# A change to a kernel

A Trainium2 kernel in raw Bass. Each change is traced through the code before it is run; then its result is given, and at the end why.

## The inputs

From the reference program:

~~~python
kernel_name = 'mk_decoder_preln_d2_seqx_r8_c05b1f'
~~~

The reference program's inputs, by name, type and shape:

~~~text
x: float32 [4, 256, 256]
ctx_512: float32 [4, 256, 64]
L0_attn_log_decay: float32 [16]
L0_attn_Wq: float32 [256, 256]
L0_attn_Wk: float32 [256, 256]
L0_attn_Wv: float32 [256, 256]
L0_attn_Wo: float32 [256, 256]
L0_attn_Wg1: float32 [256, 16]
L0_attn_Wg2: float32 [16, 256]
L0_attn_norm_w: float32 [256]
L0_xattn_W: float32 [1, 128]
L0_xattn_b: float32 [1]
L0_ffn_gate_w: float32 [16, 256]
L0_ffn_w1: float32 [16, 352, 256]
L0_ffn_w2: float32 [16, 256, 176]
L0_ffn_shared_w1: float32 [704, 256]
L0_ffn_shared_w2: float32 [256, 352]
L1_attn_wq: float32 [256, 256]
L1_attn_wk: float32 [256, 256]
L1_attn_wv: float32 [256, 256]
L1_attn_wo: float32 [256, 256]
L1_xattn_Wq: float32 [2048, 256]
L1_xattn_w_kc_q: float32 [16, 128, 192]
L1_xattn_w_kc_kv: float32 [16, 128, 64]
L1_xattn_W_qr: float32 [16, 192, 64]
L1_xattn_W_kr: float32 [16, 64, 64]
L1_xattn_Wo: float32 [256, 2048]
L1_ffn_gate_w: float32 [16, 256]
L1_ffn_w13: float32 [16, 352, 256]
L1_ffn_w2: float32 [16, 256, 176]
L1_ffn_sw13: float32 [704, 256]
L1_ffn_sw2: float32 [256, 352]
~~~

## The kernel

This version passes the check below. Parts that the changes do not touch are left out, as marked.

~~~python
from contextlib import ExitStack
import numpy as np
import concourse.bass as bass
from concourse import mybir
F32 = mybir.dt.float32
F32R = mybir.dt.float32r
BF16 = mybir.dt.bfloat16
ALU = mybir.AluOpType
ACT = mybir.ActivationFunctionType
AX = mybir.AxisListType.X
P = 128
D = 256
NB, SEQ = 4, 256
TILES = NB * SEQ // P
KD = D // P
HEADS, HD = 16, 16
EPS = 1e-5
NEG = -1e30
HALF = 512
E, TOP_K, INNER, SHARED = 16, 6, 176, 352
CHUNKS = -(-(E * INNER + SHARED) // P)
PACK = 4 * 128 + 256 + 128
RING = 5
XH, XK, XQ, XR, XC = 16, 128, 192, 64, 64
GROUPS = XH // 4
LO = XQ // 2
def pack_layout():
    at, n = {}, 0
    for name, width in (("wq", 4 * D), ("kcq", 4 * XQ), ("qrT", 2 * 4 * LO), ("krT", 4 * XC), ("kckv", 4 * XC), ("woT", 4 * D)):
        at[name] = (n, n + width)
        n += width
    return at, n
XP, XPACK = pack_layout()
def cx_layout():
    at, n = {}, 0
    for name, width in (("cosq", 3 * 2 * SEQ), ("sinq", 3 * 2 * SEQ), ("coskv", SEQ), ("sinkv", SEQ), ("gmask", 6), ("slot2", 2)):
        at[name] = (n, n + width)
        n += width
    return at, n
CX, CX_W = cx_layout()
STAGES = 6
def const_layout():
    at, n = {}, 0
    for name, width in (("ident", 128), ("dist", SEQ), ("causal", SEQ), ("neg_qs", 128),
                        ("even", 1), ("odd", 1), ("even_s", 1), ("odd_s", 1), ("block_ones", 128), ("pick16", 128), ("ones", 128),
                        ("cos", SEQ), ("sin", SEQ)):
        at[name] = (n, n + width)
        n += width
    return at, n
CONST, CONST_W = const_layout()
def build(nc, d, out, stages):
    with ExitStack() as ctx:
        def sb(name, shape, dt=F32, c=ctx):
            return c.enter_context(nc.sbuf_tensor(name, shape, dt))
        def sem(name):
            return ctx.enter_context(nc.semaphore(name))
        ps = ctx.enter_context(nc.psum_tensor("ps", [P, 8, 512], F32))
        X = sb("X", [P, TILES, D])
# ... lines 59 to 67 left out
        def k(name):
            a, b = CONST[name]
            return cst[:, a:b]
# ... lines 71 to 85 left out
        with phase:
# ... lines 87 to 94 left out
            rrec = sb("rrec", [P, 2, 512], c=phase)
            on = sb("on", [P, 4, SEQ], c=phase)
            with ExitStack() as layer0:
                DT = sb("DT", [P, HEADS, SEQ], c=layer0)
# ... lines 99 to 107 left out
        with phase:
# ... lines 109 to 118 left out
            CT = sb("CT", [64, 2, HALF], F32R, c=phase)
# ... lines 120 to 134 left out
        with phase:
            Aw = sb("Aw", [P, GROUPS, KD, 2, 4 * LO], c=phase)
            Gm = sb("Gm", [P, GROUPS, 2, 4, 128], c=phase)
            MM = sb("MM", [P, GROUPS, 2, D], c=phase)
# ... lines 139 to 153 left out
        def kx(name):
            a, b = CX[name]
            return cx[:, a:b]
# ... lines 157 to 159 left out
        x_done = sem("x_done")
# ... lines 161 to 170 left out
        pe_o, og_ready, sq_ready, pe_ss, rms_ready, rec_ready, on_ready, pe_out = map(
            sem, ("pe_o", "og_ready", "sq_ready", "pe_ss", "rms_ready", "rec_ready", "on_ready", "pe_out"))
# ... lines 173 to 192 left out
        N_FV = 24
        HALVES = 2 * NB
        SLOTS = 6
        FIRST = (4, 4)
        TURN = (4, 3)
        def score_bank(l, n):
            return FIRST[l] + n % TURN[l]
        def value_bank(l, b, m):
            return m if l else 2 * (b % 2) + m
        def out_bank(l, b):
            return 7 if l else 2 * (b % 2) + 1
        UNITS = NB * GROUPS
        def blocks(eng):
            with eng.Fori(0, CHUNKS // RING - 1) as i:
                yield i, False
            yield CHUNKS // RING - 1, True
        @block.sync
        def _(sp):
# ... lines 211 to 224 left out
            for l in range(2):
# ... lines 226 to 228 left out
                W = d[f"ffn{l}"]
                sp.wait_ge(x_done, 8 * stage)
                sp.dma_start(gwr[:, :, :], d[f"gate{l}"]).then_inc(f_gw, 16)
                for c in range(RING):
# ... lines 233 to 238 left out
                if l == 0 and stages >= 5:
                    sp.wait_ge(x_done, 8 * 3)
                    for hg in range(2):
                        sp.dma_start(wx[:, hg, :], d["wx"][hg, :, :]).then_inc(wx_in[hg], 16)
                    sp.wait_ge(x_done, 8 * 4)
                    sp.dma_start(kvc[:, :, :, :], d["kvc"]).then_inc(kvc_in, 16)
                    sp.dma_start(cx[:, :], d["cx"]).then_inc(cx_in, 16)
# ... lines 246 to 249 left out
            for b in range(NB):
                sp.wait_ge(x_done, 8 * (stages - 1) + 2 * b + 2)
                sp.dma_start(of[:, 2 * b:2 * b + 2, :], X[:, 2 * b:2 * b + 2, :]).then_inc(out_done, 16)
            sp.wait_ge(out_done, 16 * NB)
        @block.vector
        def _(v):
            def norm(n, b):
                norm_statistics(n, b)
                normalise(n, b)
            def norm_statistics(n, b):
                for t in (2 * b, 2 * b + 1):
                    if n == 0:
                        v.wait_ge(x_loaded[b], 16)
                    else:
                        v.wait_ge(x_done, 8 * (n - 1) + t + 1)
                    v.bn_stats(stats[:, t, :], X[:, t, :]).then_inc(norm_stats, 1)
                for t in (2 * b, 2 * b + 1):
                    v.wait_ge(norm_stats, 8 * n + t + 1)
                    v.bn_aggr(mv[:, t, :], stats[:, t, :]).then_inc(norm_var, 1)
            def normalise(n, b):
                two = slice(2 * b, 2 * b + 2)
                v.wait_ge(norm_sd, NB * n + b + 1)
                v.reciprocal(rstd[:, two], sd[:, two]).then_inc(norm_rstd, 1)
                v.wait_ge(norm_rstd, NB * n + b + 1)
                for t in (2 * b, 2 * b + 1):
                    v.tensor_scalar(xn[:, t, :], X[:, t, :], mv[:, t, 0:1], rstd[:, t:t + 1],
                                    ALU.subtract, ALU.mult).then_inc(norm_done, 1)
            def flat(x):
                return x.rearrange("p m s -> p (m s)")
            def project0(b):
                v.wait_ge(sig_done, 3 * b + 1)
                v.tensor_tensor(flat(qT[:, b]), ps[:, 0, :], sg[:, 0, :], ALU.mult).then_inc(q_ready, 1)
                v.wait_ge(sig_done, 3 * b + 2)
                v.scalar_tensor_tensor(flat(kE[:, b]), ps[:, 1, :], k("even"), sg[:, 1, :], ALU.mult, ALU.mult).then_inc(k_ready, 1)
                v.scalar_tensor_tensor(flat(kO[:, b]), ps[:, 1, :], k("odd"), sg[:, 1, :], ALU.mult, ALU.mult).then_inc(k_ready, 1)
                v.wait_ge(sig_done, 3 * b + 3)
                if b == 0:
                    v.wait_ge(pad_ready, 1)
                for st in range(2):
                    v.tensor_tensor(vpad[:, 2 * b + st, :, 0:HD], ps[:, 2, 256 * st:256 * st + 256].rearrange("p (h e) -> p h e", h=HEADS),
                                    sg[:, 2, 256 * st:256 * st + 256].rearrange("p (h e) -> p h e", h=HEADS), ALU.mult).then_inc(v_ready, 1)
            def project1(b):
                for j, tab in enumerate(("cos", "sin", "cos", "sin")):
                    v.wait_ge(pe_f, 4 * b + j + 1)
                    if b >= 1:
                        v.wait_ge(q_ready if j < 2 else k_sum, 4 + b if j < 2 else b)
                    v.tensor_tensor(sg[:, j, :].rearrange("p (m s) -> p m s", m=2), ps[:, j, :].rearrange("p (m s) -> p m s", m=2),
                                    k(tab).unsqueeze(1).to_broadcast([P, 2, SEQ]), ALU.mult).then_inc(rope_done, 1)
            def recip(l, b, m):
                if l == 1:
                    v.wait_ge(pe_ss, HALVES + 2 * b + m + 1)
                    v.reciprocal(rrec[:, m, :], ps[:, m, :]).then_inc(rec_ready, 1)
            def scaled(l, b, m):
                v.wait_ge(rec_ready, HALVES * l + 2 * b + m + 1)
                if b >= 1:
                    v.wait_ge(pe_out, NB * l + b)
                for e in range(2):
                    c = slice(256 * e, 256 * e + 256)
                    if l == 0:
                        v.scalar_tensor_tensor(on[:, 2 * m + e, :], og[:, m, c], normw[:, 2 * m + e:2 * m + e + 1], rrec[:, m, c],
                                               ALU.mult, ALU.mult).then_inc(on_ready, 1)
                    else:
                        v.tensor_tensor(on[:, 2 * m + e, :], og[:, m, c], rrec[:, m, c], ALU.mult).then_inc(on_ready, 1)
            def add_out(l, b):
                v.wait_ge(pe_out, NB * l + b + 1)
                for t in range(2):
                    v.tensor_tensor(X[:, 2 * b + t, :], X[:, 2 * b + t, :], ps[:, out_bank(l, b), 256 * t:256 * t + 256], ALU.add).then_inc(x_done, 1)
            def decayed(u, j):
                n = SLOTS * u + j
                v.wait_ge(pe_s, n + 1)
                bank = ps[:, score_bank(0, n), :]
                if j < 4:
                    h = 8 * (j // 2) + 2 * (2 * (u % 2) + j % 2)
                    v.tensor_tensor(P0[:, u % 2, j, :, :], bank.rearrange("p (e q) -> p e q", e=2), DT[:, h:h + 2, :], ALU.mult).then_inc(p_done, 1)
                else:
                    h = 2 * (2 * (u % 2) + j - 4)
                    v.tensor_tensor(P1[:, u % 2, j - 4::2, :, :], bank.rearrange("p (m e q) -> p m e q", m=2, e=2),
                                    DT[:, :, 0:128].rearrange("p (m h) q -> p m h q", m=2)[:, :, h:h + 2, :], ALU.mult).then_inc(p_done, 1)
            def row_max(u, j):
                n = SLOTS * u + j
                v.wait_ge(pe_s, SLOTS * HALVES + n + 1)
                bank = ps[:, score_bank(1, n), :]
                if j < 2:
                    v.tensor_reduce(nm[:, u % 2, 0, j::2, :], bank.rearrange("p (m e s) -> p m e s", m=2, e=2), AX, ALU.max, negate=True).then_inc(max_done, 1)
                else:
                    v.tensor_reduce(nm[:, u % 2, 1, j - 2, :], bank.rearrange("p (e s) -> p e s", e=2), AX, ALU.max, negate=True).then_inc(max_done, 1)
            def copy_transposed(u, g):
                n = 4 * u + g
                v.wait_ge(pe_ta, n + 1)
                v.tensor_copy(P0[:, u % 2, g, :, :].rearrange("p e q -> p (e q)"), ps[:, 2 + n % 2, :]).then_inc(ta_copied, 1)
            def attention0():
# ... lines 341 to 343 left out
                for u in range(HALVES + 2):
                    b = u // 2 - 1
                    for j in range(SLOTS):
                        if u < HALVES:
                            decayed(u, j)
                        if b < 0:
                            continue
                        if u % 2 == 0 and j in (2, 3):
                            m = j - 2
                            v.wait_ge(pe_o, 2 * b + 2)
                            v.wait_ge(gate_ready, NB)
                            v.tensor_tensor(og[:, m, :], ps[:, value_bank(0, b, m), :], sgate[:, b, m, :], ALU.mult).then_inc(og_ready, 1)
                        if (u % 2, j) == (0, 5):
                            recip(0, b, 0)
                        if (u % 2, j) == (1, 0):
                            scaled(0, b, 0)
                        if (u % 2, j) == (1, 1):
                            recip(0, b, 1)
                        if (u % 2, j) == (1, 2):
                            scaled(0, b, 1)
                        if (u % 2, j) == (1, 5):
                            add_out(0, b)
                            norm_statistics(1, b)
                        if b >= 1 and (u % 2, j) == (0, 1):
                            normalise(1, b - 1)
                normalise(1, NB - 1)
            def attention1():
                for b in range(NB):
                    project1(b)
                for u in range(HALVES + 3):
                    for j in range(SLOTS):
                        if u < HALVES:
                            row_max(u, j)
                        if j < 4 and 1 <= u <= HALVES:
                            copy_transposed(u - 1, j)
                        b = (u - 3) // 2
                        if u >= 3 and u % 2:
                            if j in (1, 3):
                                recip(1, b, j // 2)
                            if j in (2, 4):
                                scaled(1, b, j // 2 - 1)
                        if u >= 4 and (u % 2, j) == (0, 0):
                            add_out(1, b)
                            norm_statistics(4, b)
                        if u >= 4 and (u % 2, j) == (0, 3):
                            normalise(4, b)
            def experts(l):
                for kk in range(KD):
                    for hf in range(2):
                        n = 2 * kk + hf
                        v.wait_ge(f_hi, 4 * l + n + 1)
                        v.tensor_tensor(xTl[:, kk, hf, :], ps[:, n, :], xTh[:, kk, hf, :].bitcast(F32), ALU.subtract).then_inc(f_lo, 1)
                v.wait_ge(f_gwh, l + 1)
                v.tensor_tensor(gwl[:, :, :], gwr[:, :, :], gwh[:, :, :].bitcast(F32), ALU.subtract).then_inc(f_gwl, 1)
                for c in range(2):
                    split_lo(l, c, c)
                v.wait_ge(f_lg, l + 1)
                lg = ps[:, 6, 0:TILES * E].rearrange("p (t e) -> p t e", t=TILES)
# ... lines 402 to 409 left out
                v.wait_ge(f_v, base + 4)
                v.reciprocal(den[:, 1, :], den[:, 0, :]).then_inc(f_v, 1)
                v.wait_ge(f_v, base + 5)
                v.tensor_tensor(prob[:, :, 0:E], ex[:, :, :], den[:, 1, :].unsqueeze(2).to_broadcast([P, TILES, E]), ALU.mult).then_inc(f_v, 1)
# ... lines 414 to 424 left out
                if l == 1:
# ... lines 426 to 428 left out
                    v.wait_ge(f_v, base + 26)
                    v.reciprocal(den[:, 1, :], den[:, 0, :]).then_inc(f_v, 1)
                    v.wait_ge(f_v, base + 27)
                    v.tensor_tensor(comb[:, :, 0:E], comb[:, :, 0:E], den[:, 1, :].unsqueeze(2).to_broadcast([P, TILES, E]), ALU.mult).then_inc(f_v, 1)
# ... lines 433 to 449 left out
                for t in range(TILES):
                    v.wait_ge(f_yt, 4 * l + t // 2 + 1)
                    v.tensor_tensor(X[:, t, :], X[:, t, :], ps[:, 7 - t // 2, 256 * (t % 2):256 * (t % 2) + 256], ALU.add).then_inc(x_done, 1)
                    if l == 0 and t % 2:
                        norm_statistics(3, t // 2)
# ... lines 455 to 458 left out
            def split_lo(l, c, slot):
                v.wait_ge(w_hi[l], c + 1)
                v.tensor_tensor(wlo[:, slot, :], raw[:, slot, 0:PACK - 128], whi[:, slot, 0:PACK - 128].bitcast(F32), ALU.subtract).then_inc(w_lo[l], 1)
            def cross():
                v.wait_ge(x_done, 8 * 4)
                v.memset(Gm[:, :, :, :, :], 0.0).then_inc(x_zero, 1)
                v.memset(nmq[:, :, :, :], 0.0).then_inc(x_zero, 1)
# ... lines 466 to 486 left out
                def rope(w, j):
                    n = 3 * w + j
                    v.wait_ge(x_q, n + 1)
                    if w >= 1:
                        v.wait_ge(x_qr, 2 * (n - 3) + 2)
                    v.tensor_tensor(r1[:, j, :], ps[:, n % 2, :], kx("cosq")[:, 512 * j:512 * j + 512], ALU.mult).then_inc(x_r, 1)
                    v.tensor_tensor(r2[:, j, :], ps[:, n % 2, :], kx("sinq")[:, 512 * j:512 * j + 512], ALU.mult).then_inc(x_r, 1)
                def row_max(w, n):
                    v.wait_ge(x_m, 4 * w + n + 1)
                    v.tensor_reduce(nmq[:, n // 2, n % 2, 0:2], ps[:, 3 + n % 2, :].rearrange("p (e s) -> p e s", e=2),
                                    AX, ALU.max, negate=True).then_inc(x_max, 1)
                def contexts(w):
                    for ab in range(2):
                        mine, other = slice(64 * ab, 64 * ab + 64), slice(64 - 64 * ab, 128 - 64 * ab)
                        v.wait_ge(x_c, 2 * w + ab + 1)
                        v.reciprocal(recx[mine, :], ps[other, 5 + ab, :]).then_inc(x_rec, 1)
                        v.wait_ge(x_rec, 2 * w + ab + 1)
                        if w >= 1:
                            v.wait_ge(x_o, w)
                        v.tensor_tensor(ctxS[mine, :, :].rearrange("p e s -> p (e s)"), ps[mine, 5 + ab, :], recx[mine, :], ALU.mult).then_inc(x_ctx, 1)
                def add_output(b):
                    v.wait_ge(x_o, GROUPS * (b + 1))
                    for t in range(2):
                        v.tensor_tensor(X[:, 2 * b + t, :], X[:, 2 * b + t, :], ps[:, 7, 256 * t:256 * t + 256], ALU.add).then_inc(x_done, 1)
                    norm_statistics(5, b)
                for j in range(3):
# ... lines 513 to 544 left out
            if stages >= 2:
                for t in range(TILES):
# ... lines 547 to 549 left out
                    v.wait_ge(norm_done, 8 + t + 1)
                    v.scalar_tensor_tensor(X[:, t, :], xn[:, t, :], 1.0 - 0.6, X[:, t, :], ALU.mult, ALU.add).then_inc(x_done, 1)
                    if t % 2:
                        norm_statistics(2, t // 2)
# ... lines 554 to 564 left out
        def _(a):
            def norm(n, b):
                if n == 0 and b == 0:
                    a.wait_ge(eps_ready, 1)
                a.wait_ge(norm_var, 8 * n + 2 * b + 2)
                a.activation(sd[:, 2 * b:2 * b + 2], mv[:, 2 * b:2 * b + 2, 1], ACT.Sqrt, bias=epsc[:, 0:1]).then_inc(norm_sd, 1)
            def decay(heads):
                for h in heads:
                    a.activation(DT[:, h, :], k("dist"), ACT.Exp, scale=ld_bc[:, h:h + 1]).then_inc(dt_exp, 1)
            def transposed_tokens(i, b):
                a.wait_ge(pe_xt, i + 1)
                a.activation(xT4[:, :, b, :], ps[:, 7, :].rearrange("p (k s) -> p k s", k=KD), ACT.Copy).then_inc(xt_ready, 1)
            def attention0():
# ... lines 578 to 594 left out
                for b in range(NB):
# ... lines 596 to 598 left out
                    for m in range(2):
                        a.wait_ge(pe_ss, 2 * b + m + 1)
                        a.activation(rms[:, m, :], ps[:, value_bank(0, b, m), :], ACT.Ln, bias=epsc[:, 0:1], scale=1.0 / HD).then_inc(rms_ready, 1)
                    for m in range(2):
                        a.wait_ge(rms_ready, 2 * b + m + 1)
                        a.activation(rrec[:, m, :], rms[:, m, :], ACT.Exp, scale=-0.5).then_inc(rec_ready, 1)
                    norm(1, b)
            def gate(b):
                a.wait_ge(pe_gate, b + 1)
                a.activation(sgate[:, b, :, :], ps[:, 5:7, :], ACT.Sigmoid).then_inc(gate_ready, 1)
            def attention1():
                transposed_tokens(NB, 0)
                for b in range(NB):
                    if b + 1 < NB:
                        transposed_tokens(NB + b + 1, b + 1)
                    if b == 0:
                        a.wait_ge(pad_ready, 3)
                    a.wait_ge(pe_v, NB + b + 1)
                    for st in range(2):
                        a.activation(vpad[:, 2 * b + st, :, 0:HD], ps[:, 6, 256 * st:256 * st + 256].rearrange("p (h e) -> p h e", h=HEADS),
                                     ACT.Copy).then_inc(v_ready, 1)
                for u in range(HALVES + 3):
                    for j in range(SLOTS):
                        if u < HALVES:
                            probabilities(u, j)
                        if j == 0 and u >= 3 and u % 2:
                            for m in range(2):
                                a.wait_ge(pe_o, HALVES + u - 1)
                                a.activation(og[:, m, :], ps[:, value_bank(1, 0, m), :], ACT.Copy).then_inc(og_ready, 1)
                        if j in (1, 3) and 1 <= u <= HALVES:
                            n = 2 * (u - 1) + j // 2
                            a.wait_ge(pe_tb, n + 1)
                            g = 2 * (j // 2)
                            a.activation(P1[:, (u - 1) % 2, g:g + 2, :, :].rearrange("p g e q -> p (g e q)"), ps[:, 7, :], ACT.Copy).then_inc(tb_copied, 1)
                        if u >= 4 and (u % 2, j) == (0, 2):
                            norm(4, (u - 4) // 2)
            def probabilities(u, j):
                n = SLOTS * u + j
                bank = ps[:, score_bank(1, n), :]
                a.wait_ge(max_done, n + 1)
                if j < 2:
                    heads = [(Q0[:, u % 2, 2 * m + j, e, :], bank[:, 256 * m + 128 * e:256 * m + 128 * e + 128], nm[:, u % 2, 0, 2 * m + j, e:e + 1])
                             for m in range(2) for e in range(2)]
                else:
                    heads = [(Q1[:, u % 2, j - 2, e, :], bank[:, 256 * e:256 * e + 256], nm[:, u % 2, 1, j - 2, e:e + 1]) for e in range(2)]
                for dst, src, neg_max in heads:
                    last = a.activation(dst, src, ACT.Exp, bias=neg_max)
                last.then_inc(p_done, 1)
            def split_hi(l, c, slot, turn):
                a.wait_ge(raw_in[l][slot], 16 * (turn + 1))
                a.activation(whi[:, slot, :], raw[:, slot, :], ACT.Copy).then_inc(w_hi[l], 1)
            def experts(l):
                for kk in range(KD):
                    for hf in range(2):
                        n = 2 * kk + hf
                        a.wait_ge(f_pe_xt, 4 * l + n + 1)
                        a.activation(xTh[:, kk, hf, :], ps[:, n, :], ACT.Copy).then_inc(f_hi, 1)
                a.wait_ge(f_gw, 16 * (l + 1))
                a.activation(gwh[:, :, :], gwr[:, :, :], ACT.Copy).then_inc(f_gwh, 1)
                for c in range(2):
                    split_hi(l, c, c, 0)
                for hf in range(2):
                    a.wait_ge(f_lgT, 2 * l + hf + 1)
                    a.activation(lgT[:, hf, :], ps[0:E, 4 + hf, :], ACT.Copy).then_inc(f_lgTs, 1)
                a.wait_ge(f_d, l + 1)
                a.activation(ex[:, :, :], lgs[:, :, :], ACT.Exp).then_inc(f_ex, 1)
                for hf in range(2):
                    a.wait_ge(f_combT, 2 * l + hf + 1)
                    a.wait_ge(f_ones, 2 * (l + 1))
                    a.activation(CT[0:17, hf, :], ps[0:17, 6 + hf, :], ACT.Copy).then_inc(f_cth, 1)
                for i, last in blocks(a):
                    for u in range(2 * RING):
                        n = i * (2 * RING) + u
                        c = i * RING + u // 2
                        a.wait_ge(s_g[l], n + 1)
                        a.activation(sl[:, u % 2, :], ps[:, 4, :], ACT.Silu).then_inc(s_silu[l], 1)
                        a.wait_ge(s_t3[l], n + 1)
                        a.activation(ahi[:, u % 2, :], h2[:, u % 2, :], ACT.Copy).then_inc(s_ahi[l], 1)
                        if u % 2 == 0 and not (last and u // 2 + 2 >= RING):
                            split_hi(l, c + 2, (u // 2 + 2) % RING, i + (u // 2 + 2) // RING)
                for mt in range(2):
                    for hf in range(2):
                        a.wait_ge(s_y[l], 2 * CHUNKS + 1)
                        a.activation(yS[:, mt, hf, :], ps[:, 2 * mt + hf, :], ACT.Copy).then_inc(f_ys, 1)
                if l == 0:
                    for b in range(NB):
                        norm(3, b)
            def cross():
                a.wait_ge(x_done, 8 * 4)
                for hg in range(GROUPS):
                    for jj in range(4):
# ... lines 690 to 728 left out
        def _(g):
# ... lines 730 to 733 left out
            def zero_fill(l):
                g.wait_ge(x_done, 8 * (2 + 3 * l))
                g.memset(CT[:, :, :].bitcast(F32), 0.0).then_inc(f_ones, 1)
                g.memset(zeros[:, :].bitcast(F32), 0.0).then_inc(f_ones, 1)
            if stages >= 3:
                zero_fill(0)
            if stages >= 4:
                g.wait_ge(x_done, 8 * 3)
                g.memset(vpad[:, :, :, :], 0.0).then_inc(pad_ready, 1)
                g.wait_ge(pad_ready, 2)
# ... lines 744 to 766 left out
        def _(pe):
            def mm(o, l, r, start, stop):
                return pe.matmul(o, l, r, start=start, stop=stop, skip_group_check=True)
            def transposed_tokens(l, b):
                i = NB * l + b
                pe.wait_ge(norm_done, 8 * 3 * l + 2 * b + 2)
                if b >= 1:
                    pe.wait_ge(xt_ready, i)
                for kk in range(KD):
                    for t in range(2):
                        last = pe.transpose(ps[:, 7, 256 * kk + 128 * t:256 * kk + 128 * t + 128], xn[:, 2 * b + t, 128 * kk:128 * kk + 128], ident)
                last.then_inc(pe_xt, 1)
            def features(l, bank, j, b):
                w = (wqkv0, wqkv1)[l]
                for m in range(2):
                    for kk in range(KD):
                        last = mm(ps[:, bank, 256 * m:256 * m + 256], w[:, j, kk, 128 * m:128 * m + 128], xT4[:, kk, b, :], kk == 0, kk == KD - 1)
                return last
            def tokens(l, bank, j, b):
                w = (wqkv0, wqkv1)[l]
                for st in range(2):
                    for kk in range(KD):
                        last = mm(ps[:, bank, 256 * st:256 * st + 256], xT4[:, kk, b, 128 * st:128 * st + 128], w[:, j, kk, :], kk == 0, kk == KD - 1)
                return last
            def gate(b):
                pe.wait_ge(g1_ready, b + 1)
                if b >= 1:
                    pe.wait_ge(gate_ready, b)
                for grp in range(4):
                    last = mm(ps[:, 5 + grp // 2, 256 * (grp % 2):256 * (grp % 2) + 256], wg2[:, grp, :], g1S[:, b, :], True, True)
                last.then_inc(pe_gate, 1)
            def mixed_values(l, u):
                b = u // 2
                for st in range(2):
                    for m in range(2):
                        for e in range(2):
                            for gi in range(2):
                                g = 2 * (u % 2) + gi
                                last = mm(ps[32 * g:32 * g + 32, value_bank(l, b, m), 256 * e + 128 * st:256 * e + 256], vpad[:, 2 * b + st, 8 * m + 2 * g + e, :],
                                          (P0 if st == 0 else P1)[:, u % 2, 2 * m + gi, e, :], st == 0 and e == 0, st == 1)
                last.then_inc(pe_o, 1)
            def output(l, b):
                pe.wait_ge(on_ready, 4 * (NB * l + b) + 4)
                for t in range(2):
                    for grp in range(4):
                        last = mm(ps[:, out_bank(l, b), 256 * t:256 * t + 256], on[:, grp, 128 * t:128 * t + 128], wo_gap[:, l, grp, :], grp == 0, grp == 3)
                last.then_inc(pe_out, 1)
# ... lines 814 to 828 left out
            def scores_by_query(u, j):
                n, b = SLOTS * u + j, u // 2
                if n >= TURN[1]:
                    pe.wait_ge(p_done, SLOTS * HALVES + n - TURN[1] + 1)
                bank = ps[:, score_bank(1, n), :]
                if j < 2:
                    mm(bank.rearrange("p (e s) -> p e s", e=4), identb[:, :], negqs[:, :].unsqueeze(1).to_broadcast([P, 4, 128]), True, False)
                else:
                    mm(bank.rearrange("p (e s) -> p e s", e=2)[:, :, 128:256], identb[:, :], negqs[:, :].unsqueeze(1).to_broadcast([P, 2, 128]), True, False)
                g = 2 * (u % 2) + j % 2
                r = slice(32 * g, 32 * g + 32)
                for m in ((0, 1) if j < 2 else (j // 2 - 1,)):
                    for e, kk in enumerate((kE, kO)):
                        if j < 2:
                            c = 256 * m + 128 * e
                            last = mm(bank[:, c:c + 128], qT[r, b, m, 0:128], kk[r, b, m, 0:128], False, True)
                        else:
                            last = mm(bank[:, 256 * e:256 * e + 256], qT[r, b, m, 128:256], kk[r, b, m, :], False, True)
                last.then_inc(pe_s, 1)
            def transpose_a(u, g):
                n, par = 4 * u + g, u % 2
                pe.wait_ge(p_done, SLOTS * (HALVES + u) + 3 + g)
                if n >= 2:
                    pe.wait_ge(ta_copied, n - 1)
                for e in range(2):
                    pe.transpose(ps[:, 2 + n % 2, 256 * e:256 * e + 128], Q0[:, par, g, e, :], ident)
                    last = pe.transpose(ps[:, 2 + n % 2, 256 * e + 128:256 * e + 256], Q1[:, par, g, e, 0:128], ident)
                last.then_inc(pe_ta, 1)
            def transpose_b(u, half):
                n, par = 2 * u + half, u % 2
                if n >= 1:
                    pe.wait_ge(tb_copied, n)
                if half == 0 and u >= 3 and u % 2:
                    pe.wait_ge(x_done, 8 * 3 + 2 * ((u - 3) // 2) + 2)
                for c in range(4):
                    last = pe.transpose(ps[:, 7, 128 * c:128 * c + 128], Q1[:, par, 2 * half + c // 2, c % 2, 128:256], ident)
                last.then_inc(pe_tb, 1)
            def attention0():
                pe.wait_ge(const_loaded, 16)
                transposed_tokens(0, 0)
                pe.wait_ge(w0_loaded, 16 * 5)
                for b in range(NB):
                    if b + 1 < NB:
                        transposed_tokens(0, b + 1)
                    pe.wait_ge(xt_ready, b + 1)
                    if b >= 1:
# ... lines 875 to 886 left out
                gate(NB - 1)
                for u in range(HALVES + 2):
                    for j in range(SLOTS):
                        if u < HALVES:
                            if j == 0 and u % 2 == 0:
                                pe.wait_ge(q_ready, u // 2 + 1)
# ... lines 893 to 895 left out
                            scores_by_key(u, j)
                        if j == 1 and 1 <= u <= HALVES:
                            w = u - 1
                            pe.wait_ge(v_ready, 2 * (w // 2) + 2)
                            if w == 0:
                                pe.wait_ge(k_ready, 2 * NB)
                            if w == 4:
                                pe.wait_ge(x_done, 2)
                            if w == 6:
                                pe.wait_ge(x_done, 4)
                            pe.wait_ge(p_done, SLOTS * w + 6)
                            mixed_values(0, w)
                        b = u // 2 - 1
                        if b >= 0 and (u % 2, j) == (0, 4):
                            for m in range(2):
                                pe.wait_ge(sq_ready, 2 * b + m + 1)
                                mm(ps[:, value_bank(0, b, m), :], k("block_ones"), sq[:, m, :], True, True).then_inc(pe_ss, 1)
                        if b >= 0 and (u % 2, j) == (1, 4):
                            output(0, b)
            def attention1():
                pe.wait_ge(w1_loaded, 16)
                transposed_tokens(1, 0)
                for b in range(NB):
                    if b + 1 < NB:
                        transposed_tokens(1, b + 1)
                    pe.wait_ge(xt_ready, NB + b + 1)
                    if b == 0:
                        pe.wait_ge(x_done, 8 * 2 + 4)
                    else:
                        pe.wait_ge(v_ready, 2 * (NB + b))
                    tokens(1, 6, 4, b).then_inc(pe_v, 1)
                    for j in range(4):
                        if b >= 1:
                            pe.wait_ge(rope_done, 4 * (b - 1) + j + 1)
                        features(1, j, j, b).then_inc(pe_f, 1)
                pe.wait_ge(setup_v, 2)
                for u in range(HALVES + 3):
                    for j in range(SLOTS):
                        if u < HALVES:
                            if j == 0 and u % 2 == 0:
                                pe.wait_ge(q_ready, NB + u // 2 + 1)
                                pe.wait_ge(k_ready, 2 * (NB + u // 2) + 2)
                            if u == 0 and j == 2:
                                pe.wait_ge(v_ready, 4 * NB)
                            if u == 0 and j == 0:
                                pe.wait_ge(x_done, 8 * 3)
                            scores_by_query(u, j)
                        if j < 4 and 1 <= u <= HALVES:
                            if u == 1 and j == 0:
                                pe.wait_ge(rope_done, 4 * NB)
                            transpose_a(u - 1, j)
                            if j % 2:
                                transpose_b(u - 1, j // 2)
                        b = (u - 3) // 2
                        if u >= 3 and u % 2 and j == 1:
                            for m in range(2):
                                pe.wait_ge(og_ready, HALVES + 2 * b + m + 1)
                                mm(ps[:, value_bank(1, b, m), :], k("pick16"), og[:, m, :], True, True).then_inc(pe_ss, 1)
                        if u >= 3 and u % 2 and j == 5:
                            pe.wait_ge(tb_copied, min(2 * u, 2 * HALVES))
                            output(1, b)
                        if j == 5 and 1 <= u <= HALVES:
                            w = u - 1
                            pe.wait_ge(ta_copied, 4 * w + 4)
                            pe.wait_ge(tb_copied, 2 * w + 2)
                            if w >= 2 and w % 2 == 0:
                                pe.wait_ge(rec_ready, HALVES + w)
                            mixed_values(1, w)
            def experts(l):
                stage = 2 + 3 * l
                for kk in range(KD):
                    for hf in range(2):
                        for t in range(4):
                            pe.wait_ge(norm_done, 8 * stage + 4 * hf + t + 1)
                            last = pe.transpose(ps[:, 2 * kk + hf, 128 * t:128 * t + 128], xn[:, 4 * hf + t, 128 * kk:128 * kk + 128], ident)
                        last.then_inc(f_pe_xt, 1)
                pe.wait_ge(f_lo, 4 * (l + 1))
                pe.wait_ge(f_gwl, l + 1)
                for hf in range(2):
# ... lines 975 to 987 left out
                def gate_up(n, u):
                    slot, hf = u // 2 % RING, u % 2
                    pe.wait_ge(w_lo[l], nchunk(n, u) + 1)
                    pe.wait_ge(s_silu[l], n)
                    three(4, whi, wlo, slot, 0, hf).then_inc(s_g[l], 1)
                    pe.wait_ge(s_t2[l], n)
                    three(5, whi, wlo, slot, 256, hf).then_inc(s_u[l], 1)
                def three(bank, hi, lo, slot, col, hf):
                    first = True
                    for w, x in ((hi, xTh), (lo, xTh), (hi, xTl)):
                        for kk in range(KD):
                            last = mm(ps[:, bank, :], w[:, slot, col + 128 * kk:col + 128 * kk + 128], x[:, kk, hf, :], first, False)
                            first = False
                    return last
                def weights_of_experts(n, u):
                    pe.wait_ge(s_t3[l], n)
                    mm(ps[:, 6, :], whi[0:64, u // 2 % RING, PACK - 128:PACK], CT[:, u % 2, :], True, True).then_inc(s_c[l], 1)
                def down(n, u):
                    slot, hf = u // 2 % RING, u % 2
                    pe.wait_ge(s_alo[l], n + 1)
                    for mt in range(2):
                        for w, x in ((whi, ahi), (wlo, ahi), (whi, alo)):
                            last = mm(ps[:, 2 * mt + hf, :], w[:, slot, 512 + 128 * mt:640 + 128 * mt], x[:, u % 2, :], False, False)
                    last.then_inc(s_y[l], 1)
                def nchunk(n, u):
                    return cur[0] * RING + u // 2
                cur = [0]
                gate_up(0, 0)
                for t in range(TILES):
                    if t == 0:
                        pe.wait_ge(f_v, 24 if l == 0 else 24 + 28)
                    last = pe.transpose(ps[0:17, 6 + t // 4, 128 * (t % 4):128 * (t % 4) + 128], comb[:, t, :], ident)
                    if t % 4 == 3:
# ... lines 1021 to 1030 left out
                        down(n, u)
                pe.wait_ge(f_ys, 4 * (l + 1))
                for t in range(TILES):
                    for mt in range(2):
                        last = pe.transpose(ps[:, 7 - t // 2, 256 * (t % 2) + 128 * mt:256 * (t % 2) + 128 * mt + 128],
                                            yS[:, mt, t // 4, 128 * (t % 4):128 * (t % 4) + 128], ident)
                    if t % 2:
                        last.then_inc(f_yt, 1)
            def cross():
                def part_of(slot, name, rows=P):
                    a, b = XP[name]
                    return wx[0:rows, slot, a:b]
                pe.wait_ge(rec_ready, 2 * HALVES)
                for hg in range(GROUPS):
                    slot = hg % 2
                    pe.wait_ge(wx_in[slot], 16 * (hg // 2 + 1))
                    wq = part_of(slot, "wq").rearrange("p (h d) -> p h d", h=4)
                    kcq = part_of(slot, "kcq").rearrange("p (h q) -> p h q", h=4)
                    qrT = part_of(slot, "qrT", XR).rearrange("p (h f) -> p h f", h=2)
                    krT = part_of(slot, "krT", XR)
                    kckv = part_of(slot, "kckv").rearrange("p (h c) -> p h c", h=4)
                    woT = part_of(slot, "woT").rearrange("p (h n) -> p h n", h=4)
                    for jj in range(4):
                        if hg >= 1:
                            pe.wait_ge(x_a, 4 * (hg - 1) + jj + 1)
# ... lines 1056 to 1069 left out
                    b = hg
                    pe.wait_ge(*((xt_ready, 8 + b) if b else (x_done, 8 * 4)))
                    pe.wait_ge(norm_done, 8 * 4 + 2 * b + 2)
                    for kk in range(KD):
# ... lines 1074 to 1084 left out
                def latent_queries(w, j):
                    b, hg, n = w // GROUPS, w % GROUPS, 3 * w + j
                    if n >= 2:
                        pe.wait_ge(x_r, 2 * (n - 2) + 2)
                    for part in range(2):
                        for kk in range(KD):
                            last = mm(ps[:, n % 2, 256 * part:256 * part + 256], Aw[:, hg, kk, part, 128 * j:128 * j + 128], xT4[:, kk, b, :], kk == 0, kk == 1)
                    last.then_inc(x_q, 1)
                def query_side(w):
                    pe.wait_ge(x_qr, 6 * w + 6)
                    if w >= 1:
                        pe.wait_ge(x_bd, w)
                    for pair in range(2):
                        n = 0
                        for piece in (2 * pair, 2 * pair + 1):
                            j = pair + piece % 2
                            for part in range(2):
                                last = mm(ps[:, 2, 256 * pair:256 * pair + 256], Gm[:, w % GROUPS, part, piece, :], qr[:, j, part, :], n == 0, n == 3)
                                n += 1
                    last.then_inc(x_t, 1)
                def max_scores(w, n):
                    st, ab = n // 2, n % 2
                    r = slice(64 * ab, 64 * ab + 64)
                    if n == 0:
                        pe.wait_ge(x_ts, w + 1)
                    if n >= 2:
                        pe.wait_ge(x_max, 4 * w + n - 1)
                    elif w >= 1:
                        pe.wait_ge(x_p, 4 * w + n - 1)
                    for pair in range(2):
                        last = mm(ps[:, 3 + ab, 256 * pair:256 * pair + 256], tS[r, pair, 128 * st:128 * st + 128], kvT[r, w // GROUPS, :], True, True)
                    last.then_inc(x_m, 1)
                def transposed_maxima(w):
                    pe.wait_ge(x_max, 4 * w + 4)
                    for st in range(2):
                        last = pe.transpose(ps[:, 2, 128 * st:128 * st + 128], nmq[:, st, :, :].rearrange("p a n -> p (a n)"), ident)
                    last.then_inc(x_nmt, 1)
                def scores(w):
                    pe.wait_ge(x_bd, w + 1)
                    for n in range(4):
                        lt, ab = n // 2, n % 2
                        r = slice(64 * ab, 64 * ab + 64)
                        if n >= 2:
                            pe.wait_ge(x_p, 4 * w + n - 1)
                        mm(ps[:, 3 + ab, :], kvT[r, w // GROUPS, 128 * lt:128 * lt + 128], tS[r, :, :].rearrange("p e s -> p (e s)"), True, False)
                        mm(ps[:, 3 + ab, :], onesx[r, :], BDx[r, :, :].rearrange("p e s -> p (e s)"), False, True).then_inc(x_s, 1)
                def weighted_contexts(w):
                    for ab in range(2):
                        for lt in range(2):
                            pe.wait_ge(x_p, 4 * w + 2 * lt + ab + 1)
                            last = mm(ps[:, 5 + ab, :], kvaug[:, 2 * (w // GROUPS) + lt, ab, :], Px[:, lt, ab, :], lt == 0, lt == 1)
                        last.then_inc(x_c, 1)
                def output(w):
                    b, hg = w // GROUPS, w % GROUPS
                    pe.wait_ge(x_ctx, 2 * w + 2)
                    if w == 0:
                        pe.wait_ge(x_kvt, 2)
                    elif hg == 0:
                        pe.wait_ge(x_done, 8 * 4 + 2 * b)
                    for t in range(2):
                        for pair in range(2):
                            last = mm(ps[:, 7, 256 * t:256 * t + 256], ctxS[:, pair, 128 * t:128 * t + 128], MM[:, hg, pair, :],
                                      hg + t + pair == 0, hg == 3 and pair == 1)
                    last.then_inc(x_o, 1)
# ... lines 1149 to 1170 left out
            if stages >= 2:
                pe.wait_ge(xb_loaded, 16 * 3)
                for t in range(TILES):
# ... lines 1174 to 1176 left out
                    else:
                        pe.wait_ge(x_done, 8)
                    mm(ps[:, t % 4, 0:SEQ], xb_l[:, b, 128 * (t % 2):128 * (t % 2) + 128], xb_r[:, b, :], True, True).then_inc(pe_xb, 1)
            if stages >= 3:
# ... lines 1181 to 1190 left out
    def put(name, a):
        lo, hi = CONST[name]
        c[:, lo:hi] = np.asarray(a, np.float32).reshape(P, hi - lo)
# ... lines 1194 to 1217 left out
    def put(name, a):
        lo, hi = CX[name]
        c[:, lo:hi] = np.asarray(a, np.float32).reshape(P, hi - lo)
    def angles(dim, feature):
        inv = np.float32(1.0) / np.float32(10000.0) ** (np.arange(0, dim, 2, dtype=np.float32) / np.float32(dim))
        return (pos * inv[feature // 2][..., None]).astype(np.float32)
# ... lines 1224 to 1236 left out
    def put(name, a):
        lo, hi = XP[name]
        o[:, 0:a.shape[1], lo:hi] = a.reshape(GROUPS, a.shape[1], hi - lo)
    def by_group(a, *axes):
        return a.reshape((GROUPS, 4) + a.shape[1:]).transpose(axes)
# ... lines 1242 to 1248 left out
def rows_to_lhs(w):
    return w.reshape(KD, P, -1).transpose(1, 0, 2)
def gap_rows(w):
    n = w.shape[1]
    o = np.zeros((4, 32, 4, n), w.dtype)
    w = w.reshape(2, 4, 2, HD, n)
    for m in range(2):
        for e in range(2):
            o[:, 0:HD, 2 * m + e] = w[m, :, e]
    return o.reshape(P, 4, n)
# ... lines 1259 to 1261 left out
    def rows(experts, shared):
        o = np.zeros((total, D), np.float32)
        o[:flat] = experts.reshape(flat, D)
        o[flat:flat + SHARED] = shared
        return o
# ... lines 1267 to 1282 left out
    half = (64, NB, SEQ)
# ... lines 1284 to 1307 left out
def kernel(**inputs):
# ... lines 1309 to 1314 left out
    for name, a in lay_out(inputs).items():
        a = _np.ascontiguousarray(a)
        arrays[f"in_{name}"] = a
        aps[name] = nc.dram_tensor(f"in_{name}", a.shape, _mybir.dt.from_np(a.dtype), kind="ExternalInput").ap()
    out = nc.dram_tensor("out", (NB, SEQ, D), F32, kind="ExternalOutput").ap()
# ... lines 1320 to 1323 left out
~~~

## The check

Each version is built for the chip and then run in the instruction-level simulator with its race detector on. The run must end, and the outputs must be finite and agree with the reference within bounds. A version can fail by a data race, a semaphore race, a deadlock, NaN or inf, wrong values, a read of memory that it has not written, or a refusal by the build. The simulator fills memory that was never written with NaN and refuses most reads of bytes that still belong to an earlier tile.

## Change 1, to the kernel above

~~~diff
--- before.py
+++ after.py
@@ -295,12 +295,12 @@
                         v.wait_ge(q_ready if j < 2 else k_sum, 4 + b if j < 2 else b)
                     v.tensor_tensor(sg[:, j, :].rearrange("p (m s) -> p m s", m=2), ps[:, j, :].rearrange("p (m s) -> p m s", m=2),
                                     k(tab).unsqueeze(1).to_broadcast([P, 2, SEQ]), ALU.mult).then_inc(rope_done, 1)
-            def recip(l, b, m):
-                if l == 1:
-                    v.wait_ge(pe_ss, HALVES + 2 * b + m + 1)
-                    v.reciprocal(rrec[:, m, :], ps[:, m, :]).then_inc(rec_ready, 1)
+            def recip(b, m, e):
+                c = slice(256 * e, 256 * e + 256)
+                v.wait_ge(pe_ss, HALVES + 2 * b + m + 1)
+                v.reciprocal(rrec[:, m, c], ps[:, m, c]).then_inc(rec_ready, 1)
             def scaled(l, b, m):
-                v.wait_ge(rec_ready, HALVES * l + 2 * b + m + 1)
+                v.wait_ge(rec_ready, 2 * b + m + 1 if l == 0 else 2 * NB + 4 * b + 2 * m + 2)
                 if b >= 1:
                     v.wait_ge(pe_out, NB * l + b)
                 for e in range(2):
@@ -353,12 +353,8 @@
                             v.wait_ge(pe_o, 2 * b + 2)
                             v.wait_ge(gate_ready, NB)
                             v.tensor_tensor(og[:, m, :], ps[:, value_bank(0, b, m), :], sgate[:, b, m, :], ALU.mult).then_inc(og_ready, 1)
-                        if (u % 2, j) == (0, 5):
-                            recip(0, b, 0)
                         if (u % 2, j) == (1, 0):
                             scaled(0, b, 0)
-                        if (u % 2, j) == (1, 1):
-                            recip(0, b, 1)
                         if (u % 2, j) == (1, 2):
                             scaled(0, b, 1)
                         if (u % 2, j) == (1, 5):
@@ -370,23 +366,22 @@
             def attention1():
                 for b in range(NB):
                     project1(b)
-                for u in range(HALVES + 3):
+                for u in range(HALVES + 4):
                     for j in range(SLOTS):
                         if u < HALVES:
                             row_max(u, j)
                         if j < 4 and 1 <= u <= HALVES:
                             copy_transposed(u - 1, j)
                         b = (u - 3) // 2
-                        if u >= 3 and u % 2:
-                            if j in (1, 3):
-                                recip(1, b, j // 2)
-                            if j in (2, 4):
+                        if 3 <= u <= HALVES + 1 and u % 2 and 1 <= j <= 4:
+                            recip(b, (j - 1) // 2, (j - 1) % 2)
+                            if j % 2 == 0:
                                 scaled(1, b, j // 2 - 1)
-                        if u >= 4 and (u % 2, j) == (0, 0):
-                            add_out(1, b)
-                            norm_statistics(4, b)
-                        if u >= 4 and (u % 2, j) == (0, 3):
-                            normalise(4, b)
+                        if u >= 4 and (u % 2, j) == (0, 5):
+                            add_out(1, (u - 4) // 2)
+                            norm_statistics(4, (u - 4) // 2)
+                        if u >= 5 and (u % 2, j) == (1, 5):
+                            normalise(4, (u - 5) // 2)
             def experts(l):
                 for kk in range(KD):
                     for hf in range(2):
@@ -617,11 +612,11 @@
                     for st in range(2):
                         a.activation(vpad[:, 2 * b + st, :, 0:HD], ps[:, 6, 256 * st:256 * st + 256].rearrange("p (h e) -> p h e", h=HEADS),
                                      ACT.Copy).then_inc(v_ready, 1)
-                for u in range(HALVES + 3):
+                for u in range(HALVES + 4):
                     for j in range(SLOTS):
                         if u < HALVES:
                             probabilities(u, j)
-                        if j == 0 and u >= 3 and u % 2:
+                        if j == 0 and 3 <= u <= HALVES + 1 and u % 2:
                             for m in range(2):
                                 a.wait_ge(pe_o, HALVES + u - 1)
                                 a.activation(og[:, m, :], ps[:, value_bank(1, 0, m), :], ACT.Copy).then_inc(og_ready, 1)
@@ -630,8 +625,8 @@
                             a.wait_ge(pe_tb, n + 1)
                             g = 2 * (j // 2)
                             a.activation(P1[:, (u - 1) % 2, g:g + 2, :, :].rearrange("p g e q -> p (g e q)"), ps[:, 7, :], ACT.Copy).then_inc(tb_copied, 1)
-                        if u >= 4 and (u % 2, j) == (0, 2):
-                            norm(4, (u - 4) // 2)
+                        if u >= 5 and (u % 2, j) == (1, 1):
+                            norm(4, (u - 5) // 2)
             def probabilities(u, j):
                 n = SLOTS * u + j
                 bank = ps[:, score_bank(1, n), :]
@@ -858,8 +853,8 @@
                 n, par = 2 * u + half, u % 2
                 if n >= 1:
                     pe.wait_ge(tb_copied, n)
-                if half == 0 and u >= 3 and u % 2:
-                    pe.wait_ge(x_done, 8 * 3 + 2 * ((u - 3) // 2) + 2)
+                if half == 0 and u >= 4 and u % 2 == 0:
+                    pe.wait_ge(x_done, 8 * 3 + 2 * ((u - 4) // 2) + 2)
                 for c in range(4):
                     last = pe.transpose(ps[:, 7, 128 * c:128 * c + 128], Q1[:, par, 2 * half + c // 2, c % 2, 128:256], ident)
                 last.then_inc(pe_tb, 1)
@@ -947,19 +942,19 @@
                             if j % 2:
                                 transpose_b(u - 1, j // 2)
                         b = (u - 3) // 2
-                        if u >= 3 and u % 2 and j == 1:
+                        if 3 <= u <= HALVES + 1 and u % 2 and j == 1:
                             for m in range(2):
                                 pe.wait_ge(og_ready, HALVES + 2 * b + m + 1)
                                 mm(ps[:, value_bank(1, b, m), :], k("pick16"), og[:, m, :], True, True).then_inc(pe_ss, 1)
-                        if u >= 3 and u % 2 and j == 5:
+                        if u >= 4 and (u % 2, j) == (0, 4):
                             pe.wait_ge(tb_copied, min(2 * u, 2 * HALVES))
-                            output(1, b)
+                            output(1, (u - 4) // 2)
                         if j == 5 and 1 <= u <= HALVES:
                             w = u - 1
                             pe.wait_ge(ta_copied, 4 * w + 4)
                             pe.wait_ge(tb_copied, 2 * w + 2)
                             if w >= 2 and w % 2 == 0:
-                                pe.wait_ge(rec_ready, HALVES + w)
+                                pe.wait_ge(rec_ready, 2 * NB + 2 * w)
                             mixed_values(1, w)
             def experts(l):
                 stage = 2 + 3 * l
@@ -1040,7 +1035,7 @@
                 def part_of(slot, name, rows=P):
                     a, b = XP[name]
                     return wx[0:rows, slot, a:b]
-                pe.wait_ge(rec_ready, 2 * HALVES)
+                pe.wait_ge(rec_ready, 6 * NB)
                 for hg in range(GROUPS):
                     slot = hg % 2
                     pe.wait_ge(wx_in[slot], 16 * (hg // 2 + 1))
~~~

### Trace

1. The hunks in order.
 - `recip(b, m, e)` does layer 1 only, on 256-column halves of `rrec` and of PSUM bank m. `scaled` gets a new `rec_ready` threshold.
 - attention0 (vector) loses two `recip(0, ...)` calls.
 - attention1 (vector) runs to `HALVES + 4`. `recip` sits at j=1..4, `add_out`/`norm_statistics` at even u with j=5, `normalise` at odd u≥5 with j=5.
 - attention1 (scalar) runs to `HALVES + 4`. The `og` copy is bounded to u≤9, and `norm(4, ...)` moves to odd u≥5, j=1.
 - `transpose_b` moves its `x_done` wait (bank 7) to even argument u≥4.
 - attention1 (tensor): the `pick16` products are bounded, `output(1, ...)` moves to even u≥4, j=4 (bank 7), and `mixed_values` waits on a new `rec_ready` count.
 - `cross` (tensor) waits for `6 * NB`.

2. `rec_ready` counts. HALVES=8, NB=4. Layer 0 gives 8 increments from the scalar engine (two per b, `ACT.Exp`). The deleted `recip(0, ...)` calls did nothing, because the old body was under `if l == 1`. Layer 1 now gives 4 per b, so 16, for a total of 24 = `6 * NB`.
 - `scaled(1,0,0)` waits 8+0+0+2=10, after the two halves of m=0 (j=1, 2). `scaled(1,0,1)` waits 12, after j=3, 4. For b=3 the waits are 22 and 24.
 - At j=2 the call order is `recip(b,0,1)` then `scaled(1,b,0)`, so the needed increment precedes its wait on the same queue.
 - Can increments of two engines mix? `scaled(0,3,1)` waits 8 on the vector queue before any layer 1 `recip`, so all scalar increments have landed first.

3. Banks 0 and 1 reused by `mixed_values(1, w)`. For w=2 the wait is 8+4=12, which is all four recips of b=0. For w=4 it is 16 and for w=6 it is 20. It is issued at u=3, j=5 on the tensor queue; the vector recips stand at u=3, j=1..4, and they need only `pe_ss` from u=3, j=1. The odd w follows its even w in program order. The last recips (b=3) are covered by `pe.wait_ge(rec_ready, 6 * NB)` before `cross`. No read of bank 0 or 1 is left uncovered.

4. Operands of the new reciprocal. `ps[:, m, c]` is one fp32 PSUM input and `rrec[:, m, c]` is SBUF, both 128×256. The two halves together cover what `scaled` reads. Legal, and fully written before use.

5. Trip counts. The vector and scalar loops reach u=11; the tensor loop keeps `HALVES + 3`, so u reaches 10. Is an output missed? `output(1, (u-4)//2)` runs at u=4,6,8,10, giving b=0..3. `add_out` runs at u=4,6,8,10. `norm` and `normalise` run at 5,7,9,11, giving b=0..3. The `og` copy, recips and `pick16` run at 3,5,7,9. All engines agree.

6. Bank 7 between `transpose_b` and `output`, b=0. At u=4 the transposes of argument 3 run at j=1 and j=3, reaching `pe_tb` 8. `output(1,0)` at j=4 waits `tb_copied` min(8,16)=8, so the scalar copies are finished. `add_out(1,0)` waits `pe_out` 5 and raises `x_done` to 26. The next bank 7 write is `transpose_b(4, 0)` at u=5, j=1, waiting 24+2*0+2=26. For b=1: output at u=6 after `tb_copied` 12, and `transpose_b(6,0)` at u=7 waits 28. Both close.

7. Bank 7 at the end. `output(1,2)` is at u=8, j=4, after `tb_copied` 16. No transposes follow at u=9, so the `x_done` 30 wait that used to precede the last output is gone. Can `output(1,3)` at u=10 overwrite bank 7 before `add_out(1,2)` has read it? It waits `on_ready` 4*(4+3)+4=32, raised by `scaled(1,3,1)` at vector u=9, j=4. `norm_statistics(4,2)`, right after `add_out(1,2)`, executes `v.wait_ge(x_done, 8 * (n - 1) + t + 1)` with n=4, t=5, that is 30. The vector engine has therefore seen both adds complete before it issues `scaled(1,3,1)`, and `on_ready` 32 carries that order to the tensor engine. The access is ordered.

8. `on`, `og` and `rrec` overwritten by the next b.
 - `scaled(1,1,0)` at u=5, j=2 waits `pe_out` 5, so `output(1,0)` has read `on`.
 - `og` is rewritten at u=5, j=0 after `pe_o` 12, raised by `mixed_values(1,3)` at tensor u=4, j=5. The tensor queue passed `output(1,0)`'s `on_ready` 20 wait at u=4, j=4, so both `scaled(1,0,*)` had read `og`. For b=3, `pe_o` 16 comes at u=8, j=5, after the `on_ready` 28 wait at j=4.
 - `rrec` is rewritten after `pe_ss`, which follows that same `og_ready` chain.

9. Deadlock test, trips u=4 and 5.
 - Vector u=4, j=5 needs `pe_s` of score (4,5). The tensor engine issues it after `output(1,0)`, which needs `on_ready` 20 (vector u=3) and `tb_copied` 8 (scalar u=4, j=3). Scalar u=4, j=3 needs `max_done` of (4,3), earlier on vector. No cycle.
 - Tensor u=5, j=1 stops for `x_done` 26. The vector reaches that add at u=4, j=5 without needing anything from tensor u=5.
 - Scalar u=5, j=1 does the P1 copy (`pe_tb` 9) and then `norm(4,0)`, waiting `norm_var` 34 from vector u=4, j=5.
 - Vector u=5, j=5 `normalise(4,0)` waits `norm_sd` 17, just supplied. Vector recips at u=5, j=1 need `pick16`, which follows the unblocked `transpose_b`. No engine waits on a later step of a blocked peer.

10. Deadlock test, tail. Scalar u=9, j=0 waits `pe_o` 16, from tensor u=8, j=5. That follows `output(1,2)`, which needs `on_ready` 28 from vector u=7. Vector u=9 produces `on_ready` 32, tensor u=10, j=4 produces `pe_out` 8, vector u=10, j=5 raises `x_done` to 32 and `norm_var` to 40, scalar u=11, j=1 gives `norm_sd` 20, and vector u=11, j=5 finishes. `cross` on scalar and vector starts at `x_done` 32, already reached.

11. Handover to `cross`. The tensor engine waits `rec_ready` 24, and before the `norm_done` 34 wait it also waits `x_done` 32. The `output(1,3)` reads of `on` are finished when `x_done` is 32, so buffers re-laid in the next phase and cleared after that wait are no longer read. Parts of `cross` are left out, including which banks its first products write; the printed entry conditions are the equivalents of the old ones.

12. Normalisation order. `norm_statistics(4,b)` and `normalise(4,b)` run in increasing b. `mv` and `sd` are sliced per b, and each reader follows `norm_var`, `norm_sd` or `norm_rstd`. `norm_done` still reaches 40 in order of t.

13. Weighing. The riskiest new access is `output(1,3)` writing bank 7 after its transposition wait vanished. It is closed by the `on_ready` 32 wait together with the vector engine's own `x_done` 30 wait in `norm_statistics(4,2)`. All counts and trips agree, so a pass is forecast; what remains is the left-out lines and their possible use of `rec_ready`.

Verdict before the run: it passes the check (chance of passing: 91 in 100).

### Result

The version passed the check.

## Why change 1 passed

A near version deadlocked:

~~~text
DeadlockException: Deadlock detected!
simulate(): machine quiescent with 56 timeline(s) still parked — deadlock:
  core 0 I-1276: parked on SemWait { wait: SyncWait { sync_type: semaphore, id: 111, ant_name: Some("norm_sd"), wait_mode: sem_ge_imm, wait_value: Some(20), wait_reg: None }, receive_overhead_ns: 7 }
  core 0 I-138: parked on SemWait { wait: SyncWait { sync_type: semaphore, id: 167, ant_name: Some("x_mm"), wait_mode: sem_ge_imm, wait_value: Some(1), wait_reg: None }, receive_overhead_ns: 0 }
[cut]
~~~

From that version to this one:

~~~diff
--- before.py
+++ after.py
@@ -617,5 +617,5 @@
                         if u < HALVES:
                             probabilities(u, j)
-                        if j == 0 and u >= 3 and u % 2:
+                        if j == 0 and 3 <= u <= HALVES + 1 and u % 2:
                             for m in range(2):
                                 a.wait_ge(pe_o, HALVES + u - 1)
~~~

The easiest place to break is the scalar engine's attention1 loop, stretched to `for u in range(HALVES + 4):` so that `norm(4, 3)` can run at u=11. The stretch also adds an odd trip to the `og` copy in the same loop. That copy does `a.wait_ge(pe_o, HALVES + u - 1)`, which at u=11 asks for 18. `mixed_values` raises `pe_o` once per call, 8 times in each layer, so it ends at 16.

The line that keeps it right is `if j == 0 and 3 <= u <= HALVES + 1 and u % 2:`, which makes u=9 the last copy, waiting for exactly 16.

The near version differs only in that line; its condition is `u >= 3`. Its scalar queue would stop at u=11, j=0, before `norm(4, 3)` at j=1. Then `norm_sd` stays at 19, and `normalise(4, 3)` on the vector engine waits for 4*4+3+1 = 20. The message prints exactly that: I-1276 parked on `norm_sd` with value 20. The wait for 18 is not in the printed part. The parked `x_mm` wait is likely downstream, but its lines are left out.

The rule comes from the code: a wait above the total of its increments never ends.

On a chip. No chip run of this version is shown, and a pass in the simulator leaves that open.

The trace in hindsight. The forecast was right. Step 5 decided it: it bounds the `og` copy to 3,5,7,9, and step 10 takes its last wait as `pe_o` 16. Neither works out that an unbounded trip at u=11 would wait for 18, and step 13 names the bank 7 write as the riskiest place instead. That order does hold: `norm_statistics(4, 2)` waits for `x_done` 30 before `scaled(1, 3, 1)` is issued. The pass, with the race detector on, settles step 11's doubt about `cross` for this simulator run; that step rested partly on left-out lines.

To carry over. When a loop is lengthened so that one late task can move to a new last trip, evaluate every other guarded body on that trip and compare its wait value with the semaphore's final total.
